# A change to a kernel

A Trainium2 kernel in raw Bass. Each change is traced through the code before it is run; then its result is given, and at the end why.

## The inputs

From the reference program:

~~~python
kernel_name = 'mk_sandwich_d1_jaxref_r4_9cf318'
~~~

The reference program's inputs, by name, type and shape:

~~~text
L0_attn_x: float32 [4, 1024, 256]
L0_attn_ln_w: float32 [256]
L0_attn_ln_b: float32 [256]
L0_attn_uv_w: float32 [1152, 256]
L0_attn_uv_b: float32 [1152]
L0_attn_gamma: float32 [2, 128]
L0_attn_beta: float32 [2, 128]
L0_attn_w: float32 [255]
L0_attn_o_w: float32 [256, 512]
L0_attn_o_b: float32 [256]
L0_ffn_ln_g: float32 [256]
L0_ffn_ln_b: float32 [256]
L0_ffn_attn_w: float32 [256, 256]
L0_ffn_attn_b: float32 [256]
L0_ffn_gate_w: float32 [256, 8]
L0_ffn_w1: float32 [8, 256, 1024]
L0_ffn_b1: float32 [8, 1024]
L0_ffn_w2: float32 [8, 1024, 256]
L0_ffn_b2: float32 [8, 256]
L0_ffn_next_w: float32 [256, 256]
L0_ffn_next_b: float32 [256]
~~~

## The kernel

This version passes the check below. Parts that the changes do not touch are left out, as marked.

~~~python
import concourse.bass as bass
from concourse import mybir
from contextlib import ExitStack
import numpy as np
f32 = mybir.dt.float32
f32r = mybir.dt.float32r
ACT = mybir.ActivationFunctionType
ALU = mybir.AluOpType
P = 128
B, T, H = 4, 1024, 256
KH = H // P
E = 512
KE = E // P
S = 128
# ... lines 15 to 17 left out
TT = T // P
# ... lines 19 to 30 left out
def is_first(n):
    return isinstance(n, int) and n == 0
# ... lines 33 to 36 left out
def wait_apart(eng, passed, *waits):
    for _, value in waits:
        eng.compute_val(value)
    eng.wait_ge(*passed)
    for sem, value in waits:
        eng.wait_ge(sem, value)
def program(nc, x, uvw, ow, w, cols, vbias, obias, cos, sin, w1, w2, aw, nw, b1, b2, nbias, out):
    bias_rows = nc.dram_tensor("bias_rows", [P, EXT], f32, kind="Internal").ap()
    x2 = nc.dram_tensor("x2_dram", [B * T, H], f32, kind="Internal").ap()
    ratios = nc.dram_tensor("ratios", [HALF], f32, kind="Internal").ap()
    ctx = ExitStack()
    with ctx:
# ... lines 49 to 133 left out
        def attn_bank(e, d):
            return M[d] if is_first(e) else M[KH + d]
        def before(e, f):
            return 0 if is_first(e) and f == 0 else KF * e + f - 1
# ... lines 138 to 147 left out
        def first_done(name):
            return first_order.index(name) + 1
# ... lines 150 to 187 left out
        x0_loaded = sem("x0_loaded")
# ... lines 189 to 197 left out
        x1_ready = sem("x1_ready")
# ... lines 199 to 217 left out
        q_ready = sem("q_ready")
        k_ready = sem("k_ready")
        v_biased = sem("v_biased")
        v_staged = sem("v_staged")
        v_ready = sem("v_ready")
# ... lines 223 to 265 left out
        ratio_ready = sem("ratio_ready")
        ratio_stored = sem("ratio_stored")
        ratio_loaded = sem("ratio_loaded")
        l5_ready = sem("l5_ready")
        etr_done = sem("etr_done")
        x4T_ready = sem("x4T_ready")
# ... lines 272 to 293 left out
        def _(sp):
            uvw_v = uvw.rearrange("(k p) n -> p k n", p=P)
            sp.dma_start(xin[:, 0:2, :], xh_v[0, 0, :, 0:2, :]).then_inc(x0_loaded, 16)
            sp.dma_start(xin[:, 2:TH, :], xh_v[0, 0, :, 2:TH, :]).then_inc(x2_loaded, 16)
            sp.dma_start(uvw_raw[:, :, 2 * E:], uvw_v[:, :, 2 * E:]).then_inc(uvw_b_loaded, 16)
            sp.dma_start(xin[:, TH:, :], xh_v[0, 1]).then_inc(xin_loaded, 16)
            sp.dma_start(uvw_raw[:, :, 0:E], uvw_v[:, :, 0:E]).then_inc(uvw_u_loaded, 16)
            sp.dma_start(cosT[:, :], cos).then_inc(rope_loaded, 16)
            sp.dma_start(sinT[:, :], sin).then_inc(rope_loaded, 16)
            sp.wait_ge(row_built, 4)
            sp.dma_start(bias_rows, row).then_inc(row_stored, 16)
            sp.dma_start(ob_row[:, :], obias.partition_broadcast(P)).then_inc(ob_loaded, 16)
            sp.wait_ge(row_stored, 16)
            sp.dma_start(bias[:, SKEW0:SKEW1],
                         bass.AP(tensor=bias_rows.tensor, offset=P - 1, ap=[[EXT - 1, P], [1, SKEW1 - SKEW0]])
                         ).then_inc(bias_loaded, 16)
            sp.dma_start(ow_raw, ow.rearrange("(k p) n -> p k n", p=P)).then_inc(ow_loaded, 16)
            sp.dma_start(b1c[:, :], b1).then_inc(b_loaded, 16)
            sp.dma_start(b2c[:, :], b2).then_inc(b_loaded, 16)
            sp.wait_ge(v_ready, TT)
            def half(b, h, ahead):
                sp.wait_ge(x2_stored, 32 * b + 16 * h)
                sp.dma_start(xres[:, :, :], xh_v[b, h]).then_inc(xres_loaded, 16)
                if ahead:
                    sp.wait_ge(x1_ready, TT * (b + 1))
                    sp.dma_start(xin[:, :, :], x_v[b + 1]).then_inc(xin_loaded, 16)
                sp.wait_ge(x2_ready, 2 * b + h + 1)
                sp.dma_start(x2_v[b, h], xres[:, :, :]).then_inc(x2_stored, 16)
            half(0, 0, True)
            half(0, 1, False)
            with sp.Fori(1, B - 1) as b:
                half(b, 0, True)
                half(b, 1, False)
            def load_x(e):
                sp.wait_ge(l5_ready, e)
# ... lines 329 to 335 stand in the diff
                wait_apart(sp, (x0_loaded, 16), (ratio_stored, 16 * (e + 1)), (x4T_ready, 2 * e))
                sp.dma_start(ratio_row[:, :], ratios.partition_broadcast(P)).then_inc(ratio_loaded, 16)
            def load_w1(e):
                sp.wait_ge(w1_ready, NQ * e)
                sp.dma_start(w1_raw[:, :, :], w1_v[e]).then_inc(w1_loaded, 16)
            def load_w2(e):
                sp.wait_ge(w2_ready, NQ * e)
                sp.dma_start(w2_raw[:, :, :], w2_v[e]).then_inc(w2_loaded, 16)
            def load_residual(e):
                sp.wait_ge(out_stored, 32 * e)
                for m in range(2):
                    sp.dma_start(xr[:, 2 * m:2 * m + 2, :], xe_v[m, e]).then_inc(xr_loaded, 16)
            def store(e):
                sp.wait_ge(out_ready, e + 1)
                for m in range(2):
                    sp.dma_start(out_v[m, e], xr[:, 2 * m:2 * m + 2, :]).then_inc(out_stored, 16)
            def load_half(h):
                sp.wait_ge(x2_stored, 32 * (B - 1) + 16 * h)
                sp.dma_start(xres[:, :, :], xh_v[B - 1, h]).then_inc(xres_loaded, 16)
            def store_half(h):
# ... lines 356 to 369 stand in the diff
            store_ratio(0)
            load_ratio(0)
# ... lines 372 to 390 stand in the diff
            store(0)
            load_residual(1)
            load_ratio(3)
            with sp.Fori(2, NX - 2) as e:
                load_x(e + 2)
                load_w1(e + 1)
                load_w2(e + 1)
                store_ratio(e + 2)
                store(e - 1)
                load_residual(e)
                load_ratio(e + 2)
            load_w1(NX - 1)
            load_w2(NX - 1)
            store(NX - 3)
            load_residual(NX - 2)
            store(NX - 2)
            load_residual(NX - 1)
            for t in range(TH):
                sp.wait_ge(out_ready, NX + t)
                sp.dma_start(out_v[t // 2, NX - 1, :, t % 2, :], xr[:, t, :]).then_inc(out_stored, 16)
            sp.wait_ge(out_stored, 32 * (NX - 1) + 16 * TH)
        @block.gpsimd
        def _(pool):
            nc.gpsimd.memset(ident[:, :], 0.0).then_inc(ident_steps, 1)
            nc.gpsimd.memset(eps[:, :, :], EPS)
            nc.gpsimd.memset(zero[:, :, :], 0.0)
            nc.gpsimd.memset(mhalf[:, :, :], -0.5).then_inc(mhalf_set, 1)
            pool.wait_ge(ident_steps, 1)
            nc.gpsimd.affine_select(out=ident[:, :], in_=ident[:, :], compare_op=ALU.not_equal, fill=1.0,
                                    base=0, pattern=[[-1, P]], channel_multiplier=1).then_inc(ident_steps, 1)
            pool.wait_ge(mhalf_set, 1)
            def normalise(c, h):
                pool.wait_ge(stats_ready, 2 * c + h - 1)
                pool.wait_ge(x1_ready, TT * c)
# ... lines 425 to 467 left out
            def shortcut(b):
                if is_first(b):
                    pool.wait_ge(ob_loaded, 16)
                for t in range(TT):
                    pool.wait_ge(x1_ready, TT * b + t + 1)
# ... lines 473 to 478 left out
            def rope_k_affine(c, h):
                wait_apart(pool, (rope_loaded, 32),
                           (base_ready, 2 * c + h + 1),
                           (k_ready, 2 * c + h))
# ... lines 483 to 495 left out
            def k_low(c, h):
                cs = slice(h * HALF, (h + 1) * HALF)
                pool.wait_ge(k_hi_ready, 2 * c + h + 1)
                nc.gpsimd.tensor_tensor(k_lo[:, cs], tk[:, :], k_hi[:, cs].bitcast(f32), ALU.subtract
                                        ).then_inc(k_ready, 1)
# ... lines 501 to 532 left out
                rates(c - 1, 1)
                k_low(c, 1)
                finish(c - 1, 1)
            def stage2(b, ahead):
                shortcut(b)
                if ahead:
                    for h in range(NH):
                        normalise(b + 1, h)
                        normalise_once(b + 1, h)
                else:
                    factors(0)
                    factors(1)
                rates(b, 0)
                if ahead:
                    finish(b, 0)
            def factors(e):
                pool.wait_ge(xstats_ready, e + 1)
                pool.wait_ge(l5_ready, e)
                pool.wait_ge(ratio_stored, 16 * e)
                n = 7 * e
                var = xmv[:, :, 1:2]
                nc.gpsimd.tensor_tensor(e1[:, :, :], var, eps[:, 0:TH, :], ALU.add).then_inc(eln_steps, 1)
                nc.gpsimd.tensor_tensor(e5[:, :, :], zero[:, 0:TH, :], xmv[:, :, 0:1], ALU.subtract
                                        ).then_inc(eln_steps, 1)
                pool.wait_ge(eln_steps, n + 2)
                nc.gpsimd.tensor_tensor(e3[:, :, :], e1[:, :, :], eps[:, 0:TH, :], ALU.mult).then_inc(eln_steps, 1)
                pool.wait_ge(eln_steps, n + 3)
                nc.gpsimd.tensor_tensor(e3[:, :, :], e3[:, :, :], var, ALU.add).then_inc(eln_steps, 1)
                pool.wait_ge(eln_steps, n + 4)
                nc.gpsimd.tensor_tensor(e4[:, :, :], e3[:, :, :], mhalf[:, 0:TH, :], ALU.pow).then_inc(eln_steps, 1)
                nc.gpsimd.tensor_tensor(e2[:, :, :], e1[:, :, :], mhalf[:, 0:TH, :], ALU.pow).then_inc(eln_steps, 1)
                pool.wait_ge(eln_steps, n + 6)
                nc.gpsimd.tensor_tensor(e6[:, :, :], e5[:, :, :], e4[:, :, :], ALU.mult).then_inc(e4_ready, 1)
# ... lines 566 to 577 stand in the diff
            def w2_low(e, q):
                ks = slice(q * WQ2, (q + 1) * WQ2)
                pool.wait_ge(w2_hi_ready, NQ * e + q + 1)
                nc.gpsimd.tensor_tensor(w2_lo[:, ks, :], w2_raw[:, ks, :], w2_hi[:, ks, :].bitcast(f32),
                                        ALU.subtract).then_inc(w2_ready, 1)
            def expert(e, first, last, ahead):
                if first:
                    w2_low(e, 0)
                    w2_low(e, 1)
                    finish(B - 1, 0)
                w2_low(e, 2)
# ... lines 589 to 599 stand in the diff
                    w2_low(e + 1, 1)
            first_rate(0)
            first_rate(1)
            pool.wait_ge(uvw_v_hi, 1)
            nc.gpsimd.tensor_tensor(uvw_lo[:, 1, E:2 * E], uvw_raw[:, 1, E:2 * E], uvw_hi[:, 1, E:2 * E].bitcast(f32),
                                    ALU.subtract).then_inc(uvw_v_split, 1)
            bias_row()
            first_rate(2)
            pool.wait_ge(uvw_u_hi, 1)
            nc.gpsimd.tensor_tensor(uvw_lo[:, :, 0:E], uvw_raw[:, :, 0:E], uvw_hi[:, :, 0:E].bitcast(f32),
                                    ALU.subtract).then_inc(uvw_u_split, 1)
            first_shortcut_rates()
            pool.wait_ge(rope_loaded, 32)
            pool.wait_ge(col_loaded, 16)
            pool.wait_ge(first_ready, 6)
            first_stage1()
            stage2(0, True)
            stage1(1)
            with pool.Fori(1, B - 1) as b:
                stage2(b, True)
                stage1(b + 1)
            stage2(B - 1, False)
            expert(0, True, False, True)
            expert(1, False, False, True)
            with pool.Fori(2, NX - 2) as e:
                expert(e, False, False, True)
            expert(NX - 2, False, False, False)
            expert(NX - 1, False, True, False)
            for t in range(TH):
                pool.wait_ge(gstats_ready, NX + t)
                nc.gpsimd.tensor_tensor(g1[:, t, :], gmv[:, t, 1:2], eps[:, t, :], ALU.add).then_inc(gfin_steps, 1)
                pool.wait_ge(gfin_steps, NX + t)
                nc.gpsimd.tensor_tensor(g2[:, t, :], g1[:, t, :], mhalf[:, t, :], ALU.pow).then_inc(g2_ready, 1)
        @block.scalar
        def _(act):
# ... lines 635 to 639 left out
            def xn(c, m):
                h, k = m // KH, m % KH
                act.wait_ge(tr_done, 4 * c + m + 1)
                if m < 2:
                    act.wait_ge(v_ready, TT * c)
# ... lines 645 to 699 left out
            def kn_high(b, n):
                act.wait_ge(kn_staged, 16 * b + n + 1)
                if n >= KR:
                    act.wait_ge(kv_done, 16 * b + n - KR + 1)
                nc.scalar.activation(kn_hi[:, n % KR, :], kt[:, n % 2, :], ACT.Copy).then_inc(kn_hi_ready, 1)
# ... lines 705 to 718 left out
            def u_tile(c, i):
                h, e = i // KE, i % KE
                act.wait_ge(uv_done, 18 * c + 2 + 2 * i + 2)
                act.wait_ge(acc_read, 8 * c)
                bank = W[(3 + 2 * i) % 4] if i < TT - 1 else A[3]
                nc.scalar.activation(u[:, e, h * HALF:(h + 1) * HALF], bank[:, :], ACT.Silu,
                                     bias=col[:, C_UVB + e:C_UVB + e + 1]).then_inc(u_ready, 1)
# ... lines 726 to 728 left out
                nc.scalar.activation(dst[:, h * HALF:(h + 1) * HALF], src[:, :], ACT.Copy).then_inc(ready, 1)
            def first_stage1():
                act.wait_ge(uvw_u_split, 1)
                act.wait_ge(uvw_b_split, 1)
                act.wait_ge(uvw_v_split, 2)
                first_v_tile(0)
                first_v_tile(1)
                first_v_tile(2)
                first_xn(2)
                first_base_half(0)
                first_u_tile(0)
                first_u_tile(1)
                first_v_tile(3)
                high(0, 0, q_staged, tq, q_hi, q_hi_ready)
                first_u_tile(2)
                first_u_tile(3)
                first_v_tile(4)
                high(0, 0, k_staged, tk, k_hi, k_hi_ready)
                first_v_tile(5)
                first_base_half(1)
                first_u_tile(4)
                first_u_tile(5)
                kn_high(0, 0)
                first_v_tile(6)
                first_u_tile(6)
                first_u_tile(7)
                first_v_tile(7)
            def stage1(c):
                for e in range(KE - 1):
                    o_high(c - 1, 1, e)
                base_half(c, 0)
                o_high(c - 1, 1, KE - 1)
# ... lines 761 to 772 stand in the diff
                    if i == 3:
                        high(c, 1, q_staged, tq, q_hi, q_hi_ready)
                    if i == 5:
                        anorm(c - 1, 1)
                        high(c, 1, k_staged, tk, k_hi, k_hi_ready)
            def shortcut(b, t):
                if t == 0:
                    act.wait_ge(r1_ready, 2 * b + 2)
                    act.wait_ge(x2_ready, 2 * b)
                nc.scalar.activation(x1o[:, t, :], xin[:, t, :], ACT.Identity, bias=nmr[:, t, :],
                                     scale=r1[:, t, :]).then_inc(x1_ready, 1)
            def stage2(b, ahead):
                for n in range(16):
                    if n:
                        kn_high(b, n)
                    if n == 1 and is_first(b):
                        high(0, 1, k_staged, tk, k_hi, k_hi_ready)
                    if n in (1, 2):
                        for t in range(TH):
                            shortcut(b, (n - 1) * TH + t)
                    if n == 3 and is_first(b):
                        act.wait_ge(ow_loaded, 16)
                        nc.scalar.activation(ow_hi[:, :, :], ow_raw, ACT.Copy).then_inc(ow_hi_ready, 1)
                    if n == 4 and is_first(b):
                        high(0, 1, q_staged, tq, q_hi, q_hi_ready)
                    if n == 9:
                        for e in range(KE):
                            o_high(b, 0, e)
                    if n == 15 and ahead:
                        anorm(b, 0)
                    if not ahead:
                        if n == 4:
                            nc.scalar.activation(warm[:, :], zero[:, 0, :], ACT.Gelu)
                            act.wait_ge(aw_loaded, 16)
                            nc.scalar.activation(aw_hi[:, :, :], aw_raw[:, :, :], ACT.Copy).then_inc(small_hi, 1)
                        if 5 <= n < 5 + NQ:
                            w1_high(0, n - 5)
                        if n == 7:
                            inner(0)
                        if n == 12:
                            turned(0, 0)
                            turned(0, 1)
                    if not ahead:
                        continue
                    if n == 8:
                        hat(b + 1, 0)
                    if n == 9:
                        xn(b + 1, 0)
                        xn(b + 1, 1)
                    if n == 10:
                        hat(b + 1, 1)
                    if n == 14:
                        xn(b + 1, 2)
                        xn(b + 1, 3)
# ... lines 827 to 832 stand in the diff
                last.then_inc(l5_ready, 1)
            def turned(e, k):
                act.wait_ge(etr_done, 2 * e + k + 1)
                act.wait_ge(attn_done, 2 * e)
                act.wait_ge(l5T_ready, 2 * e)
                if is_first(e):
                    act.wait_ge(v_ready, TT * B)
                    act.wait_ge(q_ready, 2 * B)
                    act.wait_ge(k_ready, 2 * B)
                gain, shift = col[:, C_FG + k:C_FG + k + 1], col[:, C_FB + k:C_FB + k + 1]
                nc.scalar.activation(l5_hi[:, k, :], turn_bank(e, k)[:, :], ACT.Identity, bias=shift, scale=gain)
                nc.scalar.activation(l5T[:, k, :], turn_bank(e, k)[:, :], ACT.Identity, bias=shift, scale=gain
                                     ).then_inc(l5_staged, 1)
            def xa_high(e, d):
                act.wait_ge(xa_staged, 2 * e + d + 1)
                act.wait_ge(up_done, KF * e)
                nc.scalar.activation(xa_hi[:, d, :], xa[:, d, :], ACT.Copy).then_inc(xa_hi_ready, 1)
            def hidden(e, f):
                act.wait_ge(up_done, KF * e + f + 1)
                if f >= HR or not (is_first(e)):
                    act.wait_ge(down_done, KF * e + f - HR + 1)
                act.wait_ge(h_ready, before(e, f))
                b = b1c[:, bass.ds(e * KF + f, 1)]
                nc.scalar.activation(h_hi[:, f % HR, :], HB[f % 2][:, :], ACT.Gelu, bias=b)
                nc.scalar.activation(h32[:, f % 2, :], HB[f % 2][:, :], ACT.Gelu, bias=b).then_inc(h_staged, 1)
            def y_high(e, d):
                act.wait_ge(next_done, 2 * e)
                act.wait_ge(y_ready, 2 * e)
                if d == 0:
                    act.wait_ge(y_done, e + 1)
                else:
                    act.wait_ge(down_done, KF * (e + 1))
# ... lines 865 to 879 left out
            def expert(e, first, last, ahead):
                for f in range(KF):
                    hidden(e, f)
                    if f == 0 and first:
                        o_high(B - 1, 1, KE - 1)
                    if f == 0 and not first:
                        w2_high(e, 1)
                    if f == 1 and first:
# ... lines 888 to 890 left out
                    if f == 1:
                        if not first:
                            w1_high(e, 2)
                        w2_high(e, 2)
                    if f == 2:
                        if not first:
# ... lines 897 to 900 left out
                    if f == 3 and first:
                        act.wait_ge(nw_loaded, 16)
                        nc.scalar.activation(nw_hi[:, :, :], nw_raw[:, :, :], ACT.Copy).then_inc(small_hi, 1)
                    if f == 3 and not first:
# ... lines 905 to 955 left out
        def _(dve):
            def stats(c, h):
# ... lines 958 to 961 left out
                wait_apart(dve, (x0_loaded, 16), (stats_raw, 2 * c + h - 1))
# ... lines 963 to 993 left out
            def first_v_bias(i):
                dve.wait_ge(uv_done, first_done(f"v{i}"))
                if i >= 4:
                    dve.wait_ge(v_ready, i - 3)
                nc.vector.tensor_tensor(spare[i % 4], first_bank[f"v{i}"][:, :], vb_row[:, :], ALU.add
                                        ).then_inc(v_biased, 1)
            def first_v_low(i):
                dve.wait_ge(v_staged, i + 1)
                nc.vector.tensor_tensor(v_lo[:, i, :], spare[i % 4], v_hi[:, i, :].bitcast(f32),
                                        ALU.subtract).then_inc(v_ready, 1)
# ... lines 1004 to 1023 left out
            def residual(b, h, r):
                j = 2 * h + r
                dve.wait_ge(proj_done, 4 * b + j + 1)
                if j == 0:
                    dve.wait_ge(x1o_ready, b + 1)
                pair = x1o[:, 2 * j:2 * j + 2, :].rearrange("p t d -> p (t d)")
                nc.vector.tensor_tensor(pair, W[2 + r][:, :], pair, ALU.add).then_inc(a_ready, 1)
            def astats(b, h):
                dve.wait_ge(a_ready, 4 * b + 2 * h + 2)
                for t in range(TH):
                    last = nc.vector.bn_stats(araw6[:, t, :], x1o[:, h * TH + t, :])
                last.then_inc(astats_raw, 1)
                dve.wait_ge(x2_ready, 2 * b + h)
                wait_apart(dve, (x0_loaded, 16), (astats_raw, 2 * b + h + 1))
                for t in range(TH):
                    last = nc.vector.bn_aggr(amv[:, t, :], araw6[:, t, :])
                last.then_inc(astats_ready, 1)
# ... lines 1041 to 1047 left out
            def rope_q(c, h):
                dve.wait_ge(base_ready, 2 * c + h + 1)
                dve.wait_ge(q_ready, 2 * c + h)
# ... lines 1051 to 1067 left out
            def v_bias(c, i):
                dve.wait_ge(uv_done, 18 * c + 2 + 2 * i + 1)
                dve.wait_ge(xn_ready, 4 * c)
                dve.wait_ge(v_ready, TT * c + max(i - 1, 0))
# ... lines 1072 to 1074 left out
            def v_low(c, i):
                dve.wait_ge(v_staged, TT * c + i + 1)
                nc.vector.tensor_tensor(v_lo[:, i, :], stage[:, i % 2, :], v_hi[:, i, :].bitcast(f32),
                                        ALU.subtract).then_inc(v_ready, 1)
# ... lines 1079 to 1093 left out
            def first_stage1():
# ... lines 1095 to 1098 left out
                                        uvw_hi[:, :, 2 * E:].bitcast(f32), ALU.subtract).then_inc(uvw_b_split, 1)
                first_v_bias(1)
                first_v_bias(2)
                first_v_low(0)
                first_v_bias(3)
                first_v_low(1)
                first_v_low(2)
                first_xn_low(2)
                dve.wait_ge(rope_loaded, 32)
                rope_q(0, 0)
                first_v_low(3)
                rope_q_sum(0, 0)
                first_v_bias(4)
                low(0, 0, q_hi_ready, tq, q_hi, q_lo, q_ready)
                first_v_bias(5)
                first_v_low(4)
                first_v_bias(6)
                first_v_low(5)
                first_v_bias(7)
                dve.wait_ge(bias_loaded, 16)
                dve.wait_ge(flat_built, 2)
                scaled(0, 0)
                squared(0, 0)
                scaled(0, 1)
                kn_low(0, 0)
            def stage1(c):
                gate(c - 1, 1)
                gate_low(c - 1, 1)
                v_bias(c, 0)
                rope_q(c, 0)
                v_bias(c, 1)
                rope_q_sum(c, 0)
# ... lines 1131 to 1139 stand in the diff
                astats(c - 1, 1)
                rope_q_sum(c, 1)
                v_bias(c, 4)
                v_low(c, 3)
                low(c, 1, q_hi_ready, tq, q_hi, q_lo, q_ready)
                v_bias(c, 5)
                v_low(c, 4)
                v_bias(c, 6)
                v_low(c, 5)
                scaled(c, 0)
                squared(c, 0)
                v_bias(c, 7)
                kn_low(c, 0)
                scaled(c, 1)
            def stage2(b, ahead):
                for n in range(16):
                    if n:
                        squared(b, n)
                        if n == 9:
                            gate(b, 0)
# ... lines 1160 to 1170 stand in the diff
                        rope_q_sum(0, 1)
                    if n == 4 and is_first(b):
                        dve.wait_ge(ow_hi_ready, 1)
                        nc.vector.tensor_tensor(ow_lo[:, :, :], ow_raw, ow_hi[:, :, :].bitcast(f32),
                                                ALU.subtract).then_inc(ow_split, 1)
                        low(0, 1, q_hi_ready, tq, q_hi, q_lo, q_ready)
                    if n == 9:
                        gate_low(b, 0)
                    if n == (11 if ahead else 10):
                        residual(b, 0, 0)
                        residual(b, 0, 1)
                    if not ahead:
                        if n == 10:
                            dve.wait_ge(small_hi, 1)
                            nc.vector.tensor_tensor(aw_lo[:, :, :], aw_raw[:, :, :], aw_hi[:, :, :].bitcast(f32),
# ... lines 1186 to 1205 stand in the diff
                    if n == 5:
                        dve.wait_ge(xin_loaded, 16 * (b + 2))
                        stats(b + 1, 0)
                    if n == 6:
                        stats(b + 1, 1)
                    if n == 10:
                        xn_low(b + 1, 0)
                        xn_low(b + 1, 1)
                if ahead:
                    xn_low(b + 1, 2)
                    xn_low(b + 1, 3)
            def xstats(e):
                dve.wait_ge(eln_steps, 7 * e)
                dve.wait_ge(l5_ready, e)
                dve.wait_ge(xf_loaded, 32 * (e + 1))
                for t in range(TH):
                    last = nc.vector.bn_stats(xraw6[:, t, :], xf[:, t, :])
                last.then_inc(xstats_raw, 1)
                wait_apart(dve, (xf_loaded, 32), (xstats_raw, e + 1))
                for t in range(TH):
                    last = nc.vector.bn_aggr(xmv[:, t, :], xraw6[:, t, :])
                last.then_inc(xstats_ready, 1)
            def gnorm(e):
                dve.wait_ge(g2_ready, e + 1)
                for t in range(TH):
                    last = nc.vector.tensor_scalar(g[:, t, :], g[:, t, :], gmv[:, t, 0:1], g2[:, t, :],
                                                   ALU.subtract, ALU.mult)
                last.then_inc(gn_ready, 1)
            def l5_low(e, k):
                dve.wait_ge(l5_staged, 2 * e + k + 1)
                nc.vector.tensor_tensor(l5_lo[:, k, :], l5T[:, k, :], l5_hi[:, k, :].bitcast(f32),
                                        ALU.subtract).then_inc(l5T_ready, 1)
            def x4_turned(e, k):
                dve.wait_ge(l5_staged, 2 * e + k + 1)
                dve.wait_ge(ratio_loaded, 16 * (e + 1))
# ... lines 1241 to 1251 left out
                                            ALU.subtract).then_inc(xa_ready, 1)
            def h_low(e, f):
                dve.wait_ge(h_staged, KF * e + f + 1)
                nc.vector.tensor_tensor(h_lo[:, f % HR, :], h32[:, f % 2, :], h_hi[:, f % HR, :].bitcast(f32),
                                        ALU.subtract).then_inc(h_ready, 1)
            def y_low(e, d):
                dve.wait_ge(y_staged, 2 * e + d + 1)
                nc.vector.scalar_tensor_tensor(y_lo[:, d, :], Y[d][:, :], b2c[:, bass.ds(e * KH + d, 1)],
                                               y_hi[:, d, :].bitcast(f32), ALU.add, ALU.subtract
                                               ).then_inc(y_ready, 1)
            def next_bias(e, r):
                dve.wait_ge(next_done, 2 * e + r + 1)
                nc.vector.tensor_tensor(g[:, 2 * r:2 * r + 2, :].rearrange("p t d -> p (t d)"), M[2 + r][:, :],
                                        nb_row[:, :, :].rearrange("p t d -> p (t d)"), ALU.add
                                        ).then_inc(g_biased, 1)
            def gstats(e):
                dve.wait_ge(g_ready, 2 * e + 2)
                for t in range(TH):
                    last = nc.vector.bn_stats(graw6[:, t, :], g[:, t, :])
                last.then_inc(gstats_raw, 1)
                wait_apart(dve, (xf_loaded, 32), (gstats_raw, e + 1))
                for t in range(TH):
                    last = nc.vector.bn_aggr(gmv[:, t, :], graw6[:, t, :])
                last.then_inc(gstats_ready, 1)
            def w1_low(e, q):
                ns = slice(q * WQ1, (q + 1) * WQ1)
                dve.wait_ge(w1_hi_ready, NQ * e + q + 1)
                nc.vector.tensor_tensor(w1_lo[:, :, ns], w1_raw[:, :, ns], w1_hi[:, :, ns].bitcast(f32),
                                        ALU.subtract).then_inc(w1_ready, 1)
            def expert(e, first, last, ahead):
                for f in range(KF):
                    if f == KF - 1 and not last:
# ... lines 1284 to 1289 stand in the diff
                    if f == 2 and first:
                        residual(B - 1, 1, 0)
                        residual(B - 1, 1, 1)
                        astats(B - 1, 1)
                    if f == 2 and not first:
                        w1_low(e, 3)
                        dve.wait_ge(out_ready, e - 1)
                        next_bias(e - 1, 0)
                        next_bias(e - 1, 1)
                    if f == 4 and first:
                        last_anorm(1)
                        dve.wait_ge(small_hi, 2)
                        nc.vector.tensor_tensor(nw_lo[:, :, :], nw_raw[:, :, :], nw_hi[:, :, :].bitcast(f32),
                                                ALU.subtract).then_inc(small_split, 1)
                    if f == 3 and not first:
                        gstats(e - 1)
                    if f == 3 and not last:
                        l5_low(e + 1, 0)
                        l5_low(e + 1, 1)
                        x4_turned(e + 1, 0)
                        x4_turned(e + 1, 1)
                    if f == 5 and ahead:
                        xstats(e + 2)
                    if f == 6 and not first:
                        gnorm(e - 1)
                    if f == 6 and not last:
                        w1_low(e + 1, 0)
                if not last:
                    xa_sum(e + 1, 1)
                    xa_low(e + 1)
                y_low(e, 0)
                if not last:
                    w1_low(e + 1, 1)
                    y_low(e, 1)
            dve.wait_ge(x0_loaded, 16)
# ... lines 1325 to 1389 left out
        def _(pe):
# ... lines 1391 to 1513 left out
            def scores(b, n):
                h, j = n // TT, n % TT
                if n == 0:
                    pe.wait_ge(q_ready, 2 * b + 1)
                    pe.wait_ge(k_ready, 2 * b + 1)
                    pe.wait_ge(v_biased, TT * b + 6 - is_first(b))
                elif n == 1 and is_first(b):
# ... lines 1521 to 1525 left out
                if n == TH:
                    pe.wait_ge(k_ready, 2 * b + 2)
                if n == TT:
                    pe.wait_ge(q_ready, 2 * b + 2)
# ... lines 1530 to 1532 left out
            def attend(b, n):
                h, j = n // TT, n % TT
                pe.wait_ge(kn_ready, 16 * b + n + 1)
                if h == 0:
                    pe.wait_ge(v_ready, TT * b + j + 1)
                for e in range(KE):
# ... lines 1539 to 1542 left out
                    if n == 0 and is_first(b):
# ... lines 1544 to 1553 left out
            def stage2(b, ahead):
                for n in range(16):
# ... lines 1556 to 1558 left out
                    if n == 9:
                        pe.wait_ge(o_ready, 8 * b + KE)
                        pe.wait_ge(ow_split, 1)
                        if ahead:
# ... lines 1563 to 1565 left out
                    if not ahead and n == 11:
# ... lines 1567 to 1569 left out
                    if not ahead and n == 13:
                        pe.wait_ge(small_split, 1)
                        attn(0)
                    if ahead and n == 8:
                        if is_first(b):
# ... lines 1575 to 1577 left out
                    if ahead and n == 12:
# ... lines 1579 to 1588 left out
            def attn(e):
                pe.wait_ge(l5T_ready, 2 * (e + 1))
                if is_first(e):
# ... lines 1592 to 1598 left out
            def up(e, f):
# ... lines 1600 to 1604 left out
                if is_first(e) and f < 2:
# ... lines 1606 to 1615 left out
                    pe.wait_ge(w2_ready, NQ * e + f // 2 + 1)
                pe.wait_ge(h_ready, KF * e + f + 1)
                for d in range(KH):
                    ds = slice(d * P, (d + 1) * P)
                    last = product(nc, Y[d][:, :], w2_hi[:, f, ds], w2_lo[:, f, ds], h_hi[:, f % HR, :],
                                   h_lo[:, f % HR, :], f == 0, False)
                last.then_inc(down_done, 1)
            def down_last(e, d):
                ds = slice(d * P, (d + 1) * P)
                for f in (KF - 2, KF - 1):
                    if d == 0:
                        pe.wait_ge(w2_ready, NQ * e + NQ)
                        pe.wait_ge(h_ready, KF * e + f + 1)
                    last = product(nc, Y[d][:, :], w2_hi[:, f, ds], w2_lo[:, f, ds], h_hi[:, f % HR, :],
                                   h_lo[:, f % HR, :], False, f == KF - 1)
                    if d == KH - 1:
                        last.then_inc(down_done, 1)
                if d == 0:
                    last.then_inc(y_done, 1)
            def next_tile(out, t):
                ts = slice(t * P, (t + 1) * P)
                for k in range(KH):
                    last = product(nc, out, y_hi[:, k, ts], y_lo[:, k, ts], nw_hi[:, k, :], nw_lo[:, k, :],
                                   k == 0, k == KH - 1)
                return last
            def next_layer(e):
                pe.wait_ge(y_ready, 2 * (e + 1))
                for r in range(2):
                    for s in range(2):
                        last = next_tile(M[2 + r][:, s * H:(s + 1) * H], 2 * r + s)
                    last.then_inc(next_done, 1)
            def expert(e, first, last, ahead):
# ... lines 1648 to 1653 stand in the diff
                        if not first:
                            pe.wait_ge(g_biased, 2 * e)
                        attn(e + 1)
                    if f == 2 and first:
                        pe.wait_ge(o_ready, 8 * B)
                        pe.wait_ge(xa_staged, 2)
                        projection(B - 1, 1, 0)
# ... lines 1661 to 1668 stand in the diff
                        turn(e + 1, 0)
                        turn(e + 1, 1)
                down_last(e, 0)
                down_last(e, 1)
                if not last:
                    up(e + 1, 0)
            pe.wait_ge(ident_steps, 2)
            warm_up(16)
            first_transposes(0)
            warm_up(4)
            first_transposes(1)
            warm_up(2)
            first_stage1()
            stage2(0, True)
            stage1(1)
            with pe.Fori(1, B - 1) as b:
                stage2(b, True)
                stage1(b + 1)
            stage2(B - 1, False)
            expert(0, True, False, True)
            pe.wait_ge(small_split, 2)
            expert(1, False, False, True)
            with pe.Fori(2, NX - 2) as e:
                expert(e, False, False, True)
            expert(NX - 2, False, False, False)
            expert(NX - 1, False, True, False)
            for t in range(TH):
                pe.wait_ge(y_ready, 2 * NX + t // 2)
                next_tile(M[t][:, 0:H], t).then_inc(next_done, 1)
def kernel(**inputs):
    import numpy as np
    import concourse.bacc as bacc
# ... lines 1701 to 1740 left out
    result = run_bass_kernel_spmd(nc, [fed], core_ids=[0])
    return result.results[0]["out"].reshape(B, T, H)
~~~

## The check

Each version is built for the chip and then run in the instruction-level simulator with its race detector on. The run must end, and the outputs must be finite and agree with the reference within bounds. A version can fail by a data race, a semaphore race, a deadlock, NaN or inf, wrong values, a read of memory that it has not written, or a refusal by the build. The simulator fills memory that was never written with NaN and refuses most reads of bytes that still belong to an earlier tile.

## Change 1, to the kernel above

~~~diff
--- before.py
+++ after.py
@@ -329,7 +329,7 @@
                 for m in range(2):
                     sp.dma_start(xf[:, 2 * m:2 * m + 2, :], xe_v[m, e]).then_inc(xf_loaded, 16)
             def store_ratio(e):
-                sp.wait_ge(ratio_ready, e + 1)
+                wait_apart(sp, (x0_loaded, 16), (ratio_ready, e + 1), (ratio_loaded, 16 * e))
                 with nc.allow_non_contiguous_dma(reason="512 floats, one for each token"):
                     sp.dma_start(ratios_v, ratio[:, :, 0]).then_inc(ratio_stored, 16)
             def load_ratio(e):
@@ -356,14 +356,12 @@
                 sp.wait_ge(x2_ready, 2 * (B - 1) + h + 1)
                 sp.dma_start(x2_v[B - 1, h], xres[:, :, :]).then_inc(x2_stored, 16)
             load_half(0)
-            sp.wait_ge(x1_ready, TT * B)
             sp.wait_ge(uv_done, 18 * B)
-            sp.wait_ge(v_ready, TT * B)
-            sp.wait_ge(q_ready, 2 * B)
-            sp.wait_ge(k_ready, 2 * B)
             sp.dma_start(aw_raw[:, :, :], aw.rearrange("(k p) n -> p k n", p=P)).then_inc(aw_loaded, 16)
             load_x(0)
             sp.dma_start(w1_raw[:, :, :], w1_v[0]).then_inc(w1_loaded, 16)
+            sp.wait_ge(q_ready, 2 * B)
+            sp.wait_ge(k_ready, 2 * B)
             for r in range(2):
                 sp.dma_start(nb_row[:, r, :], nbias.partition_broadcast(P)).then_inc(nb_loaded, 16)
             load_x(1)
@@ -372,19 +370,19 @@
             sp.wait_ge(qk_done, 16 * B)
             sp.dma_start(w2_raw[:, :, :], w2_v[0]).then_inc(w2_loaded, 16)
             sp.dma_start(nw_raw[:, :, :], nw.rearrange("(k p) n -> p k n", p=P)).then_inc(nw_loaded, 16)
-            store_half(0)
             store_ratio(1)
-            load_half(1)
             load_w1(1)
             load_ratio(1)
             load_x(2)
+            store_half(0)
+            load_half(1)
             load_w2(1)
+            store_ratio(2)
             store_half(1)
             load_residual(0)
-            store_ratio(2)
+            load_ratio(2)
             sp.wait_ge(x2_stored, 32 * B)
             load_x(3)
-            load_ratio(2)
             load_w1(2)
             load_w2(2)
             store_ratio(3)
@@ -566,12 +564,13 @@
                 nc.gpsimd.tensor_tensor(e7[:, :, :], e3[:, :, :], e4[:, :, :], ALU.mult).then_inc(eln_steps, 1)
                 pool.wait_ge(eln_steps, n + 7)
                 nc.gpsimd.tensor_tensor(ratio[:, :, :], e7[:, :, :], e2[:, :, :], ALU.mult).then_inc(ratio_ready, 1)
-            def result(e):
+            def result_rate(e):
                 pool.wait_ge(gstats_ready, e + 1)
                 n = e
                 nc.gpsimd.tensor_tensor(g1[:, :, :], gmv[:, :, 1:2], eps[:, 0:TH, :], ALU.add).then_inc(gfin_steps, 1)
                 pool.wait_ge(gfin_steps, n + 1)
                 nc.gpsimd.tensor_tensor(g2[:, :, :], g1[:, :, :], mhalf[:, 0:TH, :], ALU.pow).then_inc(g2_ready, 1)
+            def result(e):
                 pool.wait_ge(gn_ready, e + 1)
                 pool.wait_ge(xr_loaded, 32 * (e + 1))
                 nc.gpsimd.tensor_tensor(xr[:, :, :], xr[:, :, :], g[:, :, :], ALU.add).then_inc(out_ready, 1)
@@ -589,11 +588,13 @@
                 if first:
                     rates(B - 1, 1)
                 w2_low(e, 3)
+                if not first:
+                    result_rate(e - 1)
+                if ahead:
+                    factors(e + 2)
                 if first:
                     finish(B - 1, 1)
-                if ahead:
-                    factors(e + 2)
-                if not first:
+                else:
                     result(e - 1)
                 if not last:
                     w2_low(e + 1, 0)
@@ -761,12 +762,14 @@
                 u_tile(c, 0)
                 base_half(c, 1)
                 for i in range(TT):
+                    if i == 6:
+                        kn_high(c, 0)
+                    if i == 7:
+                        u_tile(c, i)
                     v_tile(c, i)
                     if i == 0:
                         high(c, 0, q_staged, tq, q_hi, q_hi_ready)
-                    if i == 6:
-                        kn_high(c, 0)
-                    if i:
+                    if 0 < i < 7:
                         u_tile(c, i)
                     if i == 1:
                         high(c, 0, k_staged, tk, k_hi, k_hi_ready)
@@ -827,6 +830,8 @@
             def inner(e):
                 act.wait_ge(e4_ready, e + 1)
                 act.wait_ge(etr_done, 2 * e)
+                if is_first(e):
+                    act.wait_ge(x1_ready, TT * B)
                 for t in range(TH):
                     last = nc.scalar.activation(l5[:, t, :], xf[:, t, :], ACT.Identity, bias=e6[:, t, :],
                                                 scale=e4[:, t, :])
@@ -1131,9 +1136,9 @@
                 v_low(c, 0)
                 residual(c - 1, 1, 0)
                 low(c, 0, q_hi_ready, tq, q_hi, q_lo, q_ready)
+                residual(c - 1, 1, 1)
                 rope_q(c, 1)
                 v_low(c, 1)
-                residual(c - 1, 1, 1)
                 v_bias(c, 2)
                 v_bias(c, 3)
                 v_low(c, 2)
@@ -1160,11 +1165,10 @@
                         if n < 15:
                             scaled(b, n + 1)
                         kn_low(b, n)
-                    if n in (1, 2):
-                        if is_first(b):
-                            first_v_low(n + 5)
-                        else:
-                            v_low(b, n + 5)
+                    if n in (1, 2) and is_first(b):
+                        first_v_low(n + 5)
+                    if n in (3, 4) and not is_first(b):
+                        v_low(b, n + 3)
                     if n == 2 and is_first(b):
                         rope_q(0, 1)
                     if n == 3 and is_first(b):
@@ -1186,20 +1190,20 @@
                                                     ALU.subtract).then_inc(small_split, 1)
                         if n == 5:
                             xstats(0)
-                        if n in (6, 11, 12, 14):
-                            w1_low(0, (6, 11, 12, 14).index(n))
+                        if n in (6, 7, 8, 11):
+                            w1_low(0, (6, 7, 8, 11).index(n))
                         if n == 13:
                             l5_low(0, 0)
                             l5_low(0, 1)
                             x4_turned(0, 0)
                             x4_turned(0, 1)
-                        if n == 14:
+                        if n == 12:
                             xstats(1)
                         if n == 15:
                             xa_sum(0, 0)
                             xa_sum(0, 1)
                             xa_low(0)
-                    if n == (13 if ahead else 14):
+                    if n == 13 and ahead:
                         astats(b, 0)
                     if not ahead:
                         continue
@@ -1284,6 +1288,8 @@
                         xa_sum(e + 1, 0)
                     h_low(e, f)
                     if f == 0 and first:
+                        astats(B - 1, 0)
+                    if f == 1 and first:
                         last_anorm(0)
                     if f == 1 and not first:
                         w1_low(e, 2)
@@ -1648,6 +1654,8 @@
                 if first:
                     up(e, 0)
                 for f in range(KF):
+                    if f == 2 and not first:
+                        next_layer(e - 1)
                     if f:
                         up(e, f)
                     if f == KF - 1 and not last:
@@ -1661,8 +1669,6 @@
                         projection(B - 1, 1, 1)
                     if f >= 2:
                         down(e, f - 2)
-                    if f == 2 and not first:
-                        next_layer(e - 1)
                     if f == 3 and not last:
                         if first:
                             pe.wait_ge(a_ready, 4 * B)
~~~

### Trace

1. The hunks in order.
   - SP `store_ratio`: the wait becomes `wait_apart` on x0_loaded, `ratio_ready` and `ratio_loaded` (DRAM `ratios`).
   - SP tail: the x1_ready and v_ready waits go. The q_ready and k_ready waits move behind the loads of aw_raw, xf and w1_raw. `store_half(0)`/`load_half(1)` move behind `load_x(2)`. `store_ratio(2)` and `load_ratio(2)` move up.
   - Pool: `result` is split into `result_rate` (g1, g2) and `result` (xr). `factors(e + 2)` sits between them, and before `finish(B - 1, 1)`.
   - ACT stage1: `kn_high(c, 0)` goes before `v_tile(c, 6)`, and `u_tile(c, 7)` before `v_tile(c, 7)`.
   - ACT `inner`: an x1_ready wait when first.
   - DVE stage1: `residual(c-1, 1, 1)` moves earlier.
   - DVE stage2: `v_low` 6 and 7 run at n=3, 4; `w1_low` at 6, 7, 8, 11; `xstats(1)` at 12; the last `astats(b, 0)` moves to expert(0), f=0; `last_anorm(0)` to f=1.
   - PE: `next_layer(e - 1)` goes before `up(e, 2)`.

2. Ratio counters. Can `ratio_loaded >= 16*e` block SP behind itself? store 0 asks for 0. store 1 asks for 16, after `load_ratio(0)`. store 2 asks for 32, after `load_ratio(1)`. store 3 asks for 48, and `load_ratio(2)` now stands before it. The loop trip e=2 stores 4 and asks for 64, after `load_ratio(3)`; a general trip has `load_ratio(e + 1)` from the trip before. Only one ratio load is in flight, since `load_ratio(e)` waits x4T_ready 2e, and `x4_turned(e-1, ...)` has waited ratio_loaded 16e. The full-16 rule for DMA completion in the Trainium skill (DMA: Bandwidth & Descriptors) is met. The wait adds the order between reading DRAM `ratios` and rewriting it.

3. SP order in the tail: could `load_x(2)` block forever before `store_half(0)`? It needs l5_ready 2, from `inner(1)`, which needs e4_ready 2 and etr_done 2. e4_ready 2 comes from `factors(1)` in the last pool stage2, which needs xstats_ready 2, ratio_stored 16 and l5_ready 1. `store_ratio(0)` and `load_x(1)` are issued earlier on SP. None of these named waits needs the second half of xres. The exact place of `inner(1)` in ACT's expert(0) is left out.

4. Does `load_x(2)` read x2 rows that half 0 of batch 3 has yet to store? There are 4096 tokens, 512 per step, in two 256-token pieces indexed `[m, e]`. The definition of `xe_v` is left out. If m selects 2048-token halves, e=2 reads rows 512.. and 2560.., while batch 3 begins at 3072. If each e is contiguous, e=2 ends at 1536. Both stay clear, and batches 0 to 2 are covered by `sp.wait_ge(x2_stored, 32 * (B - 1) + 16 * h)`. `load_x(3)` still stands behind x2_stored 32*B.

5. The rest of SP. `load_w1(1)` needs w1_ready 4, reached at DVE n=11. `load_ratio(1)` needs x4T_ready 2, from n=13. `store_half(0)` needs `finish(B-1, 0)`, whose xres came from `load_half(0)` at the start. `load_w2(1)` needs `w2_low(0, 3)`. `store_ratio(2)` needs `factors(2)`: xstats_ready 3 from DVE f=5, with xf_loaded 96 from `load_x(2)`, and ratio_stored 32 from `store_ratio(1)`. All are issued earlier. `store_half(1)` needs `finish(B-1, 1)`, behind `factors(2)` on pool; its xres comes from `load_half(1)`, already issued. `load_ratio(2)` needs x4T_ready 4 from DVE f=3 of expert(0). No circle.

6. The removed SP waits. Do aw_raw, xf or w1_raw overlay xin, the v stage, tq or tk? The allocation lines are left out. The visible consumers split the old protection: `inner` gains x1_ready TT*B before writing l5, `turned` already waits v_ready, q_ready and k_ready before l5_hi and l5T, and nb_row still follows q_ready and k_ready. That is coherent, but not proof for the three early destinations. This stays a residual risk.

7. ACT stage1. `kn_high(c, 0)` waits kn_staged 16c+1, from DVE work behind `v_bias(c, 6)` and `v_low(c, 5)`. `v_low(c, 5)` needs v_staged 8c+6, which `v_tile(c, 5)` gives before. `v_bias(c, 6)` asks v_ready 8c+5, met by `v_low(c, 4)`. PE `scores(c, 0)` asks v_biased 8c+6, so tiles 0 to 5 only. Nothing needs `v_tile(c, 6)`. `v_bias(c, 7)` asks v_ready 8c+6, again tiles 0 to 5. `u_tile(c, 7)` asks uv_done 18c+18, which does not name the staging of v7. Closed on the printed waits.

8. v_low late. n=3 gives tile 6 and n=4 gives tile 7, still eight per batch. PE `attend(b, 6)` wants 8b+7 and `attend(b, 7)` wants 8b+8; DVE first needs scores around n=3 to 5 and, through `kn_high`, `attend(b, 0)` and `attend(b, 1)`, and `attend(b, 5)` wants 8b+6, already there. `xn(b+1, 0)` on ACT at n=9 waits all eight. The next writer of stage on DVE, `v_bias(b+1, 0)`, waits v_ready 8(b+1). Closed.

9. residual earlier. It needs proj_done for j=3. DVE previously reached it before `v_bias(c, 2)`; now it comes before `rope_q(c, 1)` and `v_low(c, 1)`. It would block only if PE's projection stood behind the q half 1 or v_lo of tile 1. q half 1 is consumed in stage2 by `pe.wait_ge(q_ready, 2 * b + 2)`, and v_ready in `attend`, both later. a_ready keeps its order.

10. The last stage2. w1_low at 6, 7, 8, 11 consumes w1_hi_ready 1 to 4, produced on ACT at n=5 to 8. `xstats(1)` at n=12 waits eln_steps 7: `factors(0)` makes e1, e5, e3, e3, e4, e2, e7, which is seven, so its reads of xmv have ended. It waits l5_ready 1 from ACT n=7 and xf_loaded 64 from `load_x(1)`. It does not wait for `x4_turned`.

11. astats moved. Pool `rates(B-1, 0)` now waits until DVE f=0 of expert(0). Does `h_low(0, 0)` need pool first? It needs `hidden(0, 0)`, then `up(0, 0)`, fed by xa from n=15; pool supplies w2_low only for `down(0, 0)` at f=2. Then `last_anorm(0)` at f=1, `finish(B-1, 0)`, and `astats(B-1, 1)` at f=2 waits x2_ready 2(B-1)+1. The order holds and amv is not overwritten early.

12. Pool split. `result_rate(e-1)` waits gstats_ready e (DVE f=3), `factors(e+2)` waits xstats from f=5, and `result` waits gnorm from f=6: the same order as DVE. g2 is rewritten only after the previous `result` waited gn_ready. gfin_steps reaches NX-1 in the loops, then NX+t at the tail, as the waits ask.

13. PE `next_layer(e-1)` before `up(e, 2)`. It waits y_ready 2e. Does ACT need `up(e, 2)` before `y_high(e-1, 1)`? ACT `hidden(e, 2)` waits h_ready 8e+1 for KF=8 (in general KF*e+1), meaning `h_low(e, 1)`, which DVE issues after `y_low(e-1, 1)`. So y_high comes earlier. M[2] and M[3] held attn(e); `xa_sum(e, 1)` precedes `y_low(e-1, 0)` on DVE, and VectorE is strict FIFO by the Trainium skill (PSUM). y_ready therefore covers that read. The next `attn(e + 1)` waits g_biased 2e. Correction: the value of KF is among lines left out, so the general form is the one that counts.

14. Weighing. No counter, cycle or bank fault follows from the printed lines. The riskiest access is the x2 read of `load_x(2)` before `store_half(0)`, closed by the row ranges and `x2_stored >= 32 * (B - 1)`. If anything fails, a race through unseen overlays at the early SP loads is the likely form. The forecast is a pass.

Verdict before the run: it passes the check (chance of passing: 79 in 100).

### Result

The version passed the check. It also gave the right result on a Trainium2 chip.

## Why change 1 passed

A near version failed with a data race:

~~~text
RaceCondition: Single-core race (core 0)
WRITE(ratios) without proper synchronization with prior op READ(ratios) that updates ratio_loaded to 16, but this WRITE only waited on ratio_loaded >= 0. Both are SDMA packets (numbered per (queue, engine) ring, over the whole run, in the order their producers registered them): prior is packets on HWDGE queue of SP (qSPDynamicHW) engines 0,1,2,3,4,5,6,7,8,9,10,11,12,13,14,15 (#38 on engine 0); current is packets on HWDGE queue of SP (qSPDynamicHW) engines 0,1,2,3,4,5,6,7,8,9,10,11,12,13,14,15 (#41 on engine 0): the two DMAs spray these bytes over their engines differently (or the simulator doe [cut]
[cut]
~~~

From that version to this one:

~~~diff
--- before.py
+++ after.py
@@ -330,5 +330,5 @@
                     sp.dma_start(xf[:, 2 * m:2 * m + 2, :], xe_v[m, e]).then_inc(xf_loaded, 16)
             def store_ratio(e):
-                sp.wait_ge(ratio_ready, e + 1)
+                wait_apart(sp, (x0_loaded, 16), (ratio_ready, e + 1), (ratio_loaded, 16 * e))
                 with nc.allow_non_contiguous_dma(reason="512 floats, one for each token"):
                     sp.dma_start(ratios_v, ratio[:, :, 0]).then_inc(ratio_stored, 16)
~~~

`ratios` is one DRAM buffer, written by `store_ratio(e)` and read by `load_ratio(e)`, so each write must follow the previous read. The added wait `(ratio_loaded, 16 * e)` keeps that: `store_ratio(1)` needs 16, the full count of `load_ratio(0)`. It cannot block itself, because `load_ratio(e - 1)` is issued before `store_ratio(e)` throughout, the `Fori` included.

The near version had only `ratio_ready, e + 1`. Its message names WRITE(ratios) against the READ that takes `ratio_loaded` to 16, with only `>= 0` waited: by the code, `store_ratio(1)` after `load_ratio(0)`. `ratio_ready` 2 comes from `factors(1)`, which waits on the first store, not on that load.

The kernel before the change had the same short wait. There SP passed `store_half(0)` first; its x2_ready wait likely carried the order through DVE, where `x4_turned(0, ...)` waits ratio_loaded 16 before `last_anorm(0)`. The bodies of `last_anorm` and `finish` are left out. The change moves `store_half(0)` behind `store_ratio(1)`.

The deciding rule is the Trainium skill's, in DMA: Bandwidth & Descriptors: one queue does not order two DMAs that spray the shared bytes over their engines differently, and only the full 16 shows completion. The message agrees. The near version on the chip: not run.

The trace in hindsight. Step 2 decided it: the wait "adds the order between reading DRAM `ratios` and rewriting it", and its counts 0, 16, 32, 48, 64 recount correctly. One false step, 13: it says h_ready at KF*e+1 is "meaning `h_low(e, 1)`"; that count is reached by `h_low(e, 0)`. The conclusion stands, since DVE issues `y_low(e-1, 1)` before that too. Step 14 ranks the `load_x(2)` read as riskiest, while the near version broke at `ratios`. Steps 4, 6, 11 and 13 rest on left-out lines: `xe_v`, the allocations, `rates` and `last_anorm`, and KF. The pass settles the doubts of steps 4 and 6 for the simulator's race detector; on the chip it shows only that the result was right.

To carry over. When a wait-bearing store is moved behind a DMA that rewrites a shared DRAM buffer, check that the rewrite still waits, directly or through another engine, for the full completion count of the last read of that buffer.
